# A change to a kernel

A Trainium2 kernel in raw Bass. Each change is traced through the code before it is run; then its result is given, and at the end why.

## The inputs

From the reference program:

~~~python
kernel_name = 'mk_adj_preln_d4_adj_r2_cad9c5'
~~~

The reference program's inputs, by name, type and shape:

~~~text
x: float32 [16, 512, 128]
adj: float32 [512, 512]
L0_gnn_W1: float32 [128, 128]
L0_gnn_b1: float32 [128]
L0_gnn_W2: float32 [128, 128]
L0_gnn_b2: float32 [128]
L1_gnn_Wg0: float32 [128, 128]
L1_gnn_bg0: float32 [128]
L1_gnn_Wg1: float32 [128, 128]
L1_gnn_bg1: float32 [128]
L1_gnn_Wih: float32 [4, 512, 128]
L1_gnn_Whh: float32 [4, 512, 128]
L1_gnn_bih: float32 [4, 512]
L1_gnn_bhh: float32 [4, 512]
L2_gnn_W1: float32 [256, 128]
L2_gnn_b1: float32 [256]
L2_gnn_g1: float32 [256]
L2_gnn_be1: float32 [256]
L2_gnn_W2: float32 [128, 256]
L2_gnn_b2: float32 [128]
L2_gnn_g2: float32 [128]
L2_gnn_be2: float32 [128]
L3_gnn_Wqkv: float32 [128, 384]
L3_gnn_Wo: float32 [128, 128]
~~~

## The kernel

This version passes the check below. Parts that the changes do not touch are left out, as marked.

~~~python
from contextlib import ExitStack, contextmanager
import concourse.bass as bass
from concourse import mybir
F32=mybir.dt.float32
BF16=mybir.dt.bfloat16
ALU=mybir.AluOpType
ACT=mybir.ActivationFunctionType
AX=mybir.AxisListType
P=128
N=512
NT=N//P
class Steps:
    def __init__(self, sem, base=0):
        self.sem, self.base, self.n = sem, base, 0
    def inc(self, ins):
        self.n += 1
        ins.then_inc(self.sem, 1)
    def at(self):
        return self.base + self.n
# ... lines 20 to 25 left out
        def _(pool):
            for b in (ident,ones,below,sub):
                nc.gpsimd.memset(b[:],1.0).then_inc(filled,1)
            pool.wait_ge(filled,4)
            nc.gpsimd.affine_select(out=ident[:],in_=ident[:],compare_op=ALU.is_equal,fill=0.0,base=0,pattern=[[-1,P]],channel_multiplier=1).then_inc(shaped,1)
            nc.gpsimd.affine_select(out=below[:],in_=below[:],compare_op=ALU.is_gt,fill=0.0,base=-1,pattern=[[P,NT],[-1,N]],channel_multiplier=1).then_inc(shaped,1)
            nc.gpsimd.affine_select(out=sub[:],in_=sub[:],compare_op=ALU.is_equal,fill=0.0,base=-1,pattern=[[P,NT],[-1,N]],channel_multiplier=1).then_inc(shaped,1)
            pool.wait_ge(shaped,3)
def laplacian(nc, sem, psum, ident, adj_dram, adj, adjT, deg, L):
    with ExitStack() as c:
        sb1=lambda n,s: c.enter_context(nc.sbuf_tensor(n,s,F32))
        st=sb1("lap_stats",[P,12,NT]); tmp=sb1("lap_tmp",[P,NT,N]); tmp2=sb1("lap_tmp2",[P,NT,N]); row=sb1("lap_row",[P,N])
# ... lines 38 to 41 left out
            def _(sp):
                sp.dma_start(adj[:],adj_dram.rearrange("(t p) n -> p t n",p=P)).then_inc(loaded,16)
                sp.wait_ge(loaded,16)
            @block.tensor
            def _(pe):
                pe.wait_ge(loaded,16)
                for t in range(NT):
                    for s in range(NT):
                        ins=nc.tensor.transpose(psum[t][:,s*P:(s+1)*P],adj[:,s,t*P:(t+1)*P],ident[:])
                    ins.then_inc(tr,1)
                pe.wait_ge(step,DIS)
                for t in range(NT):
                    ins=nc.tensor.matmul(psum[4][:,t*P:(t+1)*P],st[:,7,t:t+1].broadcast_to([P,P]),ident[:],start=True,stop=True)
                ins.then_inc(bc,1)
            @block.scalar
            def _(act):
                for t in range(NT):
                    act.wait_ge(tr,t+1)
                    nc.scalar.copy(adjT[:,t,:],psum[t][:]).then_inc(copied,1)
                act.wait_ge(step,5+NT)
                nc.scalar.activation(st[:,4,:],st[:,3,:],ACT.Sqrt).then_inc(rt,1)
# ... lines 63 to 65 left out
                def link(ins):
                    k.inc(ins); v.wait_ge(step,k.at())
# ... lines 68 to 146 left out
def tridiagonalise(nc, sem, psum, ident, ones, below, sub, A0, A1_, V, tau, esub):
    with ExitStack() as c:
        sb1=lambda n,s: c.enter_context(nc.sbuf_tensor(n,s,F32))
        SLOTS=2*PANEL; Y_,C_,E_,X_,Z_,PC_,D_,G_=range(8); CW=G_+2*SLOTS; ROW0=64
# ... lines 151 to 158 left out
        root=sem("root"); t2_ready=sem("twice_norm_ready"); s_ready=sem("shift_ready"); ub_ready=sem("bu_ready"); ubh_ready=sem("half_bu_ready"); kept=sem("refl_kept"); gt_copied=sem("pairs_rows_copied"); A_copied=sem("A_copied"); squares=sem("rest_squares")
# ... lines 160 to 170 left out
        Y,R,H,T2,N2_,S_,T0,Q,KAP,KAPH=range(10)
        with nc.Block() as block:
            @block.tensor
            def _(pe):
# ... lines 175 to 194 left out
                def row_selected(m, t):
                    n=4+2*pending(m)[1] if pending(m) else 4
                    lo=PC_-X_ if m>=TAIL else 0
# ... lines 198 to 273 left out
            def _(act):
                def pairs_turned(p):
                    lo=G_+SLOTS*(p%2); sl=slice(panel_block(p),NT)
# ... lines 277 to 327 left out
                def link(ins):
                    k.inc(ins); v.wait_ge(ds,k.at())
# ... lines 330 to 389 left out
                        mark("S",nc.vector.tensor_tensor(col(S_),col(T2),col(H),ALU.mult))
# ... lines 391 to 493 left out
def diagonal_rows(nc, sem, psum, ident, A_cols, esub, d, e, neg_d, neg_e2, bound, k_index):
    with ExitStack() as c:
        sb1=lambda n,s: c.enter_context(nc.sbuf_tensor(n,s,F32))
        blk=sb1("diag_blk",[P,NT,P]); dc=sb1("d_col",[P,NT]); ab=sb1("abs_de",[P,2,N]); mx=sb1("max_de",[P,2]); ki=c.enter_context(nc.sbuf_tensor("k_int",[P,NT],mybir.dt.int32))
        step=sem("diag_step"); bc=sem("diag_bc"); io=sem("diag_iota")
        with nc.Block() as block:
            @block.gpsimd
            def _(pool):
                nc.gpsimd.iota(ki[:],[[P,NT]],base=0,channel_multiplier=1).then_inc(io,1)
            @block.tensor
            def _(pe):
                pe.wait_ge(step,NT+1)
                for t in range(NT):
                    ins=nc.tensor.matmul(psum[0][:,t*P:(t+1)*P],dc[:,t:t+1].broadcast_to([P,P]),ident[:],start=True,stop=True)
                ins.then_inc(bc,1)
# ... lines 509 to 511 left out
                def link(ins):
                    k.inc(ins); v.wait_ge(step,k.at())
# ... lines 514 to 532 left out
GRID=32
# ... lines 534 to 540 left out
BLK=8
# ... lines 542 to 550 left out
def eigenvalues(nc, sem, psum, ident, neg_d, neg_e2, bound, k_index, lam, V, tau):
    with ExitStack() as c:
        sb1=lambda n,s: c.enter_context(nc.sbuf_tensor(n,s,F32))
        half_width=lambda n,s: c.enter_context(nc.sbuf_tensor(n,s,mybir.dt.bfloat16))
# ... lines 555 to 557 left out
        bias=sb1("sign_bias",[P,1]); sign=half_width("sturm_signs",[P,2,(BLK+1)*G2]); same=half_width("sign_kept",[P,2,BLK*G2]); ident_b=half_width("ident_flags",[P,P])
# ... lines 559 to 561 left out
        step=sem("sturm_step"); points=sem("points_ready"); xd_ready=sem("x_less_d_ready"); swp=sem("sturm_row"); io=sem("grid_iota"); ready=sem("products_ready"); signed=sem("signs_ready"); paired=sem("signs_paired"); squared=sem("signs_squared"); counted=sem("signs_counted"); gcount=sem("grid_counted"); gps=sem("grid_ps"); scaled=sem("neg_d_scaled"); grid_copied=sem("grid_copied"); gsum=sem("grid_summed")
        BLOCKS=N//2//BLK
# ... lines 564 to 569 left out
        with nc.Block() as block:
            @block.gpsimd
            def _(pool):
                nc.gpsimd.iota(gi[:],[[1,GRID]],base=1,channel_multiplier=GRID).then_inc(io,1)
                pool.wait_ge(factor_sb,2)
                nc.gpsimd.affine_select(out=M[0][:],in_=M[0][:],compare_op=ALU.is_gt,fill=0.0,base=0,pattern=[[0,NT],[1,P]],channel_multiplier=-1).then_inc(masked,1)
# ... lines 576 to 678 left out
            def _(v):
                k=Steps(step)
                def link(ins):
                    k.inc(ins); v.wait_ge(step,k.at())
# ... lines 683 to 686 left out
                def counts(s):
# ... lines 688 to 696 left out
                    for h in range(BLOCKS):
                        first,last=h==0,h==BLOCKS-1
# ... lines 699 to 761 left out
                    last=poly[:,0,0]; down_,up_=slice(0,GRID),slice(GRID,G2)
# ... lines 763 to 905 left out
def eigenvectors(nc, sem, psum, ident, d, e, lam, Z, Zt):
    with ExitStack() as c:
        sb1=lambda n,s: c.enter_context(nc.sbuf_tensor(n,s,F32))
# ... lines 909 to 923 left out
        with nc.Block() as block:
            @block.gpsimd
            def _(pool):
                for l in range(1,LANES):
                    h=N>>l
                    odd=lambda a: a.rearrange("p (b two h) -> p b two h",two=2,h=h)[:,:,1,:]
                    blocks=lambda a: a.rearrange("p (b h) -> p b h",h=h)
                    nc.gpsimd.tensor_copy(blocks(ecut[l-1][:,0]),odd(e[:,1:N+1])).then_inc(ecut_copied,1)
                    nc.gpsimd.tensor_copy(blocks(ecut[l-1][:,1]),odd(e[:,0:N][:,::-1])).then_inc(ecut_copied,1)
                pool.wait_ge(ecut_copied,2*(LANES-1))
                for l in range(1,LANES):
                    h=N>>l
                    nc.gpsimd.memset(ecut[l-1][:,:,h-1::h],0.0).then_inc(ecut_copied,1)
                pool.wait_ge(ecut_copied,3*(LANES-1))
# ... lines 938 to 959 left out
            def _(act):
                for j in range(NL):
                    act.wait_ge(row,ops_through(j))
                    leaf=ring[:,j%DEEP]
                    for a,l in enumerate(lanes_at(j)):
                        for dr in range(2):
                            src=leaf[:,dr,:,a*NT:(a+1)*NT].rearrange("p r g -> p g r")
# ... lines 967 to 1017 left out
def vectors_from_factors(nc, sem, psum, ident, d, e, lam, lane, cut, ecut, Z, Zt):
    with ExitStack() as c:
        sb1=lambda n,s: c.enter_context(nc.sbuf_tensor(n,s,F32))
# ... lines 1021 to 1024 left out
        step=sem("vec2_step"); io=sem("vec2_iota"); bc=sem("lam_bc"); sq=sem("norm2_ready"); rt=sem("norm_root"); zt_ready=sem("zt_ready"); zp=sem("z_ps"); hot_ready=sem("twist_ready"); hot_copied=sem("twist_copied"); swept=sem("lane_swept"); cut_swept=sem("cut_swept")
        sc=lambda j: s4[:,j,:]
        MN,MXP,NRM,Y,R,INV,ZL,RHO,VU,VAL,ACTV,REM,SGN,T0,T1=range(15)
        with nc.Block() as block:
            @block.gpsimd
            def _(pool):
                nc.gpsimd.iota(di[:],[[-1,N]],base=N,channel_multiplier=0).then_inc(io,1)
            @block.tensor
            def _(pe):
                for g in range(NT):
                    ins=nc.tensor.matmul(psum[0][:,g*P:(g+1)*P],lam[:,g:g+1].broadcast_to([P,P]),ident[:],start=True,stop=True)
                ins.then_inc(bc,1)
                pe.wait_ge(zt_ready,1)
                for t in range(NT):
                    for g in range(NT):
                        ins=nc.tensor.transpose(psum[t+1][:,g*P:(g+1)*P],Zt[:,g,t*P:(t+1)*P],ident[:])
                    ins.then_inc(zp,1)
            @block.scalar
            def _(act):
                def twist_of(l):
                    h=N>>l
                    if l>=3: act.wait_ge(cut_swept,l-2)
                    for dr in range(2):
                        for g in range(NT):
                            src=hot[:,g] if dr==0 else hot[:,g,::-1]
# ... lines 1050 to 1062 left out
                def link(ins):
                    k.inc(ins); v.wait_ge(step,k.at())
# ... lines 1065 to 1160 left out
def back_transform(nc, sem, psum, ident, V, TT, U, UT, prm, w, raw):
    with ExitStack() as c:
        sb1=lambda n,s: c.enter_context(nc.sbuf_tensor(n,s,F32))
# ... lines 1164 to 1169 left out
            def _(sp):
                load(nc,sp,ld,prm,w,raw)
# ... lines 1172 to 1193 left out
            def _(act):
                for x,b in enumerate(reversed(range(NT))):
                    act.wait_ge(vt_ps,x+1)
                    nc.scalar.copy(VT[:,b,b*P:N],TURN[x%2][:,b*P:N]).then_inc(vt_sb,1)
                for t in (1,3):
                    act.wait_ge(ut_ps,t+1)
                    nc.scalar.copy(UT[:,t,:],(psum[5],psum[6],psum[3],psum[7])[t][:]).then_inc(ut_sb,1)
                act.wait_ge(ut_sb,2)
# ... lines 1202 to 1218 left out
def symmetric_eigenvectors(nc, sem, psum, ident, ones, prm, adj, adjT, deg, U, UT, wih, whh, keep, until_arranged):
    with ExitStack() as c:
        def scope():
            stack=c.enter_context(ExitStack())
            return stack, lambda name,shape: stack.enter_context(nc.sbuf_tensor(name,shape,F32))
# ... lines 1224 to 1226 left out
        subdiagonal,sb=scope()
        esub=sb("esub",[P,N])
        masks,sb=scope()
        below=sb("below",[P,NT,N]); sub=sb("sub",[P,NT,N])
        constants(nc,sem,ident,ones,below,sub)
        laplacian(nc,sem,psum,ident,prm["adj"],adj,adjT,deg,A)
        tridiagonalise(nc,sem,psum,ident,ones,below,sub,A,U,V,tau,esub)
        masks.close()
        tables,sb=scope()
# ... lines 1236 to 1243 left out
B=16
D=128
GROUP=4
EPS=1e-5
MAX_SKIP=4
def batch(ap4, b):
    return ap4[:, :, bass.ds(b, 1), :].rearrange("p t o d -> p t (o d)")
def parameter_tensors(nc, keep, until_arranged, wih, whh):
    sb=lambda n,s: keep.enter_context(nc.sbuf_tensor(n,s,F32)); sb1=lambda n,s: until_arranged.enter_context(nc.sbuf_tensor(n,s,F32))
    w={"X":sb("x",[P,NT,B,D]),"WihT":wih,"WhhT":whh,"cols":sb("param_cols",[P,NROWS]),"L2W1T":sb("L2W1T",[P,2*P]),"L2W2T":sb("L2W2T",[P,2*P]),"gate_bias":sb("gate_bias",[P,2,16]),
       "L0_gnn_b2":sb("l0b2_row",[P,D]),"L1_gnn_bg1":sb("bg1_row",[P,D])}
    for n in ("L0_gnn_W1","L0_gnn_W2","L1_gnn_Wg0","L1_gnn_Wg1","L3_gnn_Wo"): w[n]=sb(n,[P,P])
    w["L3_gnn_Wqkv"]=sb("Wqkv",[P,3*P])
    raw={"rows":sb1("param_rows",[NROWS,P]),"lw":[sb1("wih_in",[P,16,P]),sb1("whh_in",[P,16,P])],"w1":sb1("l2w1_in",[P,2,P]),"w2":sb1("l2w2_in",[P,2*P])}
    return w,raw
def load(nc, sp, ld, prm, w, raw):
    def get(dst,src):
        sp.dma_start(dst,src).then_inc(ld,16)
    for t in range(NT):
        get(w["X"][:,t],prm["x"][:,t*P:(t+1)*P,:].rearrange("b p d -> p b d"))
    for name,(r,k) in ROWS.items():
        src=prm[name]
        src=src.rearrange("a (g j) -> (a g) j",j=P) if len(src.shape)==2 else src.rearrange("(g j) -> g j",j=P)
        get(raw["rows"][r:r+k,:],src)
# ... lines 1268 to 1271 left out
    for n in ("L0_gnn_W1","L0_gnn_W2","L1_gnn_Wg0","L1_gnn_Wg1","L3_gnn_Wo","L3_gnn_Wqkv"):
# ... lines 1273 to 1276 left out
def arrange_parameters(nc, sem, psum, ident, w, raw):
        rows,lw,w1,w2=raw["rows"],raw["lw"],raw["w1"],raw["w2"]
        tp=sem("param_ps"); ev=sem("param_done")
        with nc.Block() as block:
            @block.tensor
            def _(pe):
                for q in range(8):
                    for u in range(4):
                        ins=nc.tensor.transpose(psum[q][:,u*P:(u+1)*P],lw[q//4][:,(q%4)*4+u,:],ident[:])
                    ins.then_inc(tp,1)
                pe.wait_ge(ev,3)
                nc.tensor.transpose(psum[0][:,0:NROWS],rows[:],ident[0:NROWS,0:NROWS]).then_inc(tp,1)
                for u in range(2):
                    nc.tensor.transpose(psum[1][:,u*P:(u+1)*P],w1[:,u,:],ident[:])
                for u in range(2):
                    ins=nc.tensor.transpose(psum[1][:,(u+2)*P:(u+3)*P],w2[:,u*P:(u+1)*P],ident[:])
                ins.then_inc(tp,1)
            @block.vector
            def _(v):
                for q in range(8):
                    v.wait_ge(tp,q+1)
                    dst=(w["WihT"],w["WhhT"])[q//4][:,(q%4)*4:(q%4)*4+4,:].rearrange("p g k -> p (g k)")
                    nc.vector.tensor_scalar(dst,psum[q][:],(1.0,0.5)[q//4],None,ALU.mult).then_inc(ev,1)
                v.wait_ge(tp,9)
                nc.vector.tensor_copy(w["cols"][:],psum[0][:,0:NROWS]).then_inc(ev,1)
                v.wait_ge(tp,10)
                nc.vector.tensor_copy(w["L2W1T"][:],psum[1][:,0:2*P]).then_inc(ev,1)
                nc.vector.tensor_copy(w["L2W2T"][:],psum[1][:,2*P:4*P]).then_inc(ev,1)
                v.wait_ge(ev,11)
                nc.vector.tensor_tensor(w["gate_bias"][:,0],w["cols"][:,0:16],w["cols"][:,16:32],ALU.add).then_inc(ev,1)
                v.wait_ge(ev,12)
                nc.vector.tensor_scalar(w["gate_bias"][:,1],w["gate_bias"][:,0],0.5,None,ALU.mult).then_inc(ev,1)
                v.wait_ge(ev,13)
# ... lines 1310 to 1375 stand in the diff
    cols=w["cols"]; b1,bg0=cols[:,32:33],cols[:,42:43]
    W1,W2,b2row=w["L0_gnn_W1"],w["L0_gnn_W2"],w["L0_gnn_b2"]; Wg0,Wg1,bg1row=w["L1_gnn_Wg0"],w["L1_gnn_Wg1"],w["L1_gnn_bg1"]
    NG=B//GROUP; SP_,GC=0,1
    MEAN,DIF,VAR,Y_,Q,RS,NB=range(7)
    with ExitStack() as c:
        sb1=lambda n,s: c.enter_context(nc.sbuf_tensor(n,s,F32))
        ag=sb1("agg",[P,2,N]); hd=sb1("hid",[P,2,N]); hb=sb1("hid_raw",[P,2,N]); os=sb1("lin2",[P,NT,GROUP,D])
        bs=sb1("ln_bn",[P,2,NT,GROUP,6]); st=sb1("ln_stats",[P,2,8,NT,GROUP])
# ... lines 1384 to 1386 left out
        hid_biased=sem("hid_biased"); stats=(sem("ln_stats_0"),sem("ln_stats_1")); step=sem("ln_step"); var_ready=(sem("ln_var_0"),sem("ln_var_1")); root=(sem("ln_root_0"),sem("ln_root_1")); coef=(sem("ln_coef_0"),sem("ln_coef_1")); h_ready=(sem("h_ready_0"),sem("h_ready_1"))
        gm=sem("gm_step"); rowsum_ready=sem("gm_rowsum_ready"); rowsum_ps=sem("gm_rowsum_ps"); bias_ready=sem("gm_bias_ready"); deg_ready=sem("gm_deg_ready"); deg_root=sem("gm_deg_root"); dis_ready=sem("gm_dis_ready"); dis_ps=sem("gm_dis_ps"); row_copied=sem("gm_row_copied")
        AGG,HID,OUT,Y=psum[0:2],psum[2:4],psum[4:6],psum[6:8]
        with nc.Block() as block:
            @block.tensor
            def _(pe):
                def layer(L, g, M1, Wa, Wb, finish):
                    g4=g*GROUP
                    for s,u in order(3):
                        b=g4+u
                        if s==0:
# ... lines 1398 to 1400 left out
                            for t in range(NT):
                                ins=nc.tensor.matmul(AGG[u%2][:],H[:,t,b,:],M1[:,t,:],start=t==0,stop=t==NT-1)
# ... lines 1403 to 1416 left out
                    for j in range(NT):
                        if g4+j>=2: pe.wait_ge(y_sb[L],g4+j-1)
                        elif L==GC: pe.wait_ge(y_sb[SP_],B)
                        for t in range(NT):
                            if L==SP_:
                                ins=nc.tensor.matmul(Y[j%2][:],UT[:,t,j*P:(j+1)*P],os[:,t].rearrange("p u d -> p (u d)"),start=t==0,stop=t==NT-1)
# ... lines 1423 to 1440 left out
            def _(act):
# ... lines 1442 to 1444 left out
                def normalise(n, g, u):
                    if u==0: act.wait_ge(coef[n],g+1)
                    if n==1 and u==0: act.wait_ge(agg_ps[SP_],(g+1)*GROUP)
                    for t in range(NT):
                        nc.scalar.activation(H[:,t,g*GROUP+u,:],X[:,t,g*GROUP+u,:],ACT.Relu,bias=st[:,n,NB,t,u:u+1],scale=st[:,n,RS,t,u:u+1]).then_inc(h_ready[n],1)
# ... lines 1450 to 1492 left out
            def _(v):
                k=Steps(step)
                def link(ins):
                    k.inc(ins); v.wait_ge(step,k.at())
                def statistics(n, g, lo, hi):
                    for u in range(lo,hi):
                        for t in range(NT):
                            nc.vector.bn_stats(bs[:,n,t,u,:],X[:,t,g*GROUP+u,:]).then_inc(stats[n],1)
                def variance(n, g):
                    me,mo,ve,vo=(bs[:,n,:,:,i] for i in (1,4,2,5))
                    s=lambda i: st[:,n,i]
                    v.wait_ge(stats[n],(g+1)*GROUP*NT)
                    if g: v.wait_ge(h_ready[n],g*GROUP*NT)
                    k.inc(nc.vector.tensor_tensor(s(MEAN),me,mo,ALU.add))
                    k.inc(nc.vector.tensor_tensor(s(DIF),me,mo,ALU.subtract))
                    link(nc.vector.tensor_tensor(s(VAR),ve,vo,ALU.add))
                    k.inc(nc.vector.tensor_scalar(s(MEAN),s(MEAN),0.5,None,ALU.mult))
                    link(nc.vector.scalar_tensor_tensor(out=s(Q),in0=s(DIF),scalar=0.25*D,in1=s(DIF),op0=ALU.mult,op1=ALU.mult))
                    link(nc.vector.tensor_tensor(s(VAR),s(VAR),s(Q),ALU.add))
                    nc.vector.tensor_scalar(s(VAR),s(VAR),1.0/D,EPS,ALU.mult,ALU.add).then_inc(var_ready[n],1)
                def coefficients(n, g):
                    s=lambda i: st[:,n,i]
                    v.wait_ge(root[n],g+1); v.wait_ge(var_ready[n],g+1)
                    link(nc.vector.reciprocal(s(Q),s(Y_)))
                    link(nc.vector.tensor_tensor(s(Q),s(Q),s(VAR),ALU.mult))
                    link(nc.vector.tensor_tensor(s(Q),s(Q),s(Y_),ALU.add))
                    link(nc.vector.tensor_scalar(s(Q),s(Q),0.5,None,ALU.mult))
                    link(nc.vector.reciprocal(s(RS),s(Q)))
                    nc.vector.scalar_tensor_tensor(out=s(NB),in0=s(MEAN),scalar=-1.0,in1=s(RS),op0=ALU.mult,op1=ALU.mult).then_inc(coef[n],1)
# ... lines 1522 to 1532 left out
                for g in range(NG):
# ... lines 1534 to 1544 left out
                    for j in range(NT):
                        v.wait_ge(y_ps[SP_],g4+j+1)
                        xs=X[:,j,g4:g4+GROUP,:].rearrange("p u d -> p (u d)")
# ... lines 1548 to 1582 left out
def recurrent_layer(nc, sem, psum, HT, WihT, WhhT, gate_bias):
# ... lines 1584 to 1604 left out
    with ExitStack() as c:
        sb1=lambda n,s: c.enter_context(nc.sbuf_tensor(n,s,F32))
# ... lines 1607 to 1614 left out
        with nc.Block() as block:
            @block.gpsimd
            def _(pool):
                read_by={}
                for p,ch,s in by_phase:
                    pool.wait_ge(outd,outs_needed(p,ch))
                    if (ch%2,s) in read_by: pool.wait_ge(gates_sb,read_by[ch%2,s]+1)
                    nc.gpsimd.tensor_copy(phase(p,ch,s),nodes(p,ch,s)).then_inc(phased,1)
                    read_by[ch%2,s]=steps.index((p,ch//2,s,ch%2))
                pool.wait_ge(phased,len(by_phase))
            @block.tensor
            def _(pe):
                for n,(p,j,s,u) in enumerate(steps):
# ... lines 1628 to 1635 left out
                    pe.wait_ge(st,n-1)
# ... lines 1637 to 1639 left out
            def _(act):
                def tail(n):
                    p,j,s,u=steps[n]; w=width(p)
                    act.wait_ge(cell,n+1)
                    nc.scalar.activation(th[:,u,0:w],C[:,u,0:w],ACT.Tanh,scale=0.5).then_inc(tc,1)
                for n,(p,j,s,u) in enumerate(steps):
                    if n>=2: act.wait_ge(st,n-1)
                    for i,g in enumerate(GATES):
# ... lines 1648 to 1650 left out
                        ins=nc.scalar.activation(gt[:,u,g,0:width(p)],bank(p,u,g),ACT.Tanh,bias=gate_bias[:,0 if g==G else 1,k:k+1],scale=1.0 if g==G else 0.5)
# ... lines 1652 to 1658 left out
            def _(v):
                k=Steps(loc)
                def tail(n):
# ... lines 1662 to 1664 left out
                    nc.vector.scalar_tensor_tensor(out=h2[:,u,0:w],in0=gt[:,u,O,0:w],scalar=1.0,in1=th[:,u,0:w],op0=ALU.add,op1=ALU.mult).then_inc(st,1)
                    if s==p-1:
                        v.wait_ge(st,n+1)
                        nc.vector.tensor_scalar(nodes(p,2*j+u,s),shaped(p,h2[:,u,0:w]),0.5,None,ALU.mult).then_inc(outd,1)
                for n,(p,j,s,u) in enumerate(steps):
                    w=width(p); g_=lambda g: gt[:,u,g,0:w]
                    v.wait_ge(ig_sb,n+1)
                    if n>=2: v.wait_ge(tc,n-1)
                    if s==0:
                        nc.vector.scalar_tensor_tensor(out=C[:,u,0:w],in0=g_(I),scalar=1.0,in1=g_(G),op0=ALU.add,op1=ALU.mult).then_inc(cell,1)
                    else:
                        k.inc(nc.vector.scalar_tensor_tensor(out=ia[:,u,0:w],in0=g_(I),scalar=1.0,in1=g_(G),op0=ALU.add,op1=ALU.mult))
                        v.wait_ge(f_sb,forgets[n])
                        k.inc(nc.vector.scalar_tensor_tensor(out=fa[:,u,0:w],in0=g_(F_),scalar=1.0,in1=C[:,u,0:w],op0=ALU.add,op1=ALU.mult))
                        v.wait_ge(loc,k.at())
                        nc.vector.scalar_tensor_tensor(out=C[:,u,0:w],in0=fa[:,u,0:w],scalar=0.5,in1=ia[:,u,0:w],op0=ALU.mult,op1=ALU.add).then_inc(cell,1)
# ... lines 1681 to 1717 stand in the diff
        def coefficients(tag, lo, hi, stats):
            step=sem("bnc_step"+tag); rt=sem("bnc_root"+tag); vr=sem("bnc_var"+tag)
            g0,b0=(35,37) if lo==0 else (40,41)
            n=hi-lo
            VAR,Y,R,Z,RS=(co[:,i,lo:hi] for i in range(5))
            with nc.Block() as block:
                @block.scalar
                def _(act):
                    act.wait_ge(vr,1)
                    nc.scalar.activation(Y,VAR,ACT.Sqrt).then_inc(rt,1)
                @block.vector
                def _(v):
                    k=Steps(step)
                    def link(ins):
                        k.inc(ins); v.wait_ge(step,k.at())
                    for i in range(lo,hi):
                        link(nc.vector.bn_aggr(ag[:,i,:],stats[i-lo]))
                    nc.vector.tensor_scalar(VAR,ag[:,lo:hi,1],EPS,None,ALU.add).then_inc(vr,1)
                    v.wait_ge(vr,1); v.wait_ge(rt,1)
                    link(nc.vector.reciprocal(R,Y))
                    link(nc.vector.tensor_tensor(R,R,VAR,ALU.mult))
                    link(nc.vector.tensor_tensor(R,R,Y,ALU.add))
                    link(nc.vector.tensor_scalar(R,R,0.5,None,ALU.mult))
                    link(nc.vector.reciprocal(RS,R))
                    link(nc.vector.tensor_tensor(scl[:,lo:hi],RS,cols[:,g0:g0+n],ALU.mult))
                    link(nc.vector.tensor_tensor(Z,ag[:,lo:hi,0],scl[:,lo:hi],ALU.mult))
                    link(nc.vector.tensor_tensor(bia[:,lo:hi],cols[:,b0:b0+n],Z,ALU.subtract))
        with ExitStack() as c2:
            sb2=lambda n,s: c2.enter_context(nc.sbuf_tensor(n,s,F32))
            a=sb2("bn_agg",[P,2,N]); bs=sb2("ln_bn_2",[P,2,NT,GROUP,6]); ls=sb2("ln_stats_2",[P,2,8,NT,GROUP])
            MEAN,DIF,VAR_,Y_,Q,RS_,NB=range(7)
            tps=sem("bn0_turned_ps"); added=sem("bn0_added"); stats=sem("bn0_ln_stats"); step=sem("bn0_ln_step"); var_ready=sem("bn0_ln_var"); root=sem("bn0_ln_root"); coef=sem("bn0_ln_coef"); h_ready=sem("bn0_h_ready")
            aps=sem("bn1_agg_ps"); asb=sem("bn1_agg_sb"); pps=sem("bn1_ps"); psb=sem("bn1_sb"); sts=sem("bn1_stats")
            TURN,AGG,PRE=psum[0:2],psum[2:4],psum[4:8]
# ... lines 1752 to 1754 left out
            with nc.Block() as block:
                @block.tensor
                def _(pe):
                    def turned(b):
                        if b>=2: pe.wait_ge(added,b-1)
                        for t in range(NT):
                            ins=nc.tensor.transpose(TURN[b%2][:,t*P:(t+1)*P],HT[:,b,t*P:(t+1)*P],ident[:])
                        ins.then_inc(tps,1)
                    def first_linear(b):
                        pe.wait_ge(asb,b+1)
                        if b>=2: pe.wait_ge(psb,2*(b-1))
                        for f in range(2):
                            nc.tensor.matmul(PRE[2*(b%2)+f][:],W1T[:,f*P:(f+1)*P],a[:,b%2],start=True,stop=True).then_inc(pps,1)
# ... lines 1768 to 1778 left out
                def _(act):
# ... lines 1780 to 1782 left out
                    def normalise(b):
                        g,u=divmod(b,GROUP)
                        act.wait_ge(coef,g+1)
                        for t in range(NT):
                            nc.scalar.activation(H[:,t,b,:],X[:,t,b,:],ACT.Relu,bias=ls[:,g%2,NB,t,u:u+1],scale=ls[:,g%2,RS_,t,u:u+1]).then_inc(h_ready,1)
# ... lines 1788 to 1805 left out
                def _(v):
                    k=Steps(step)
                    def link(ins):
                        k.inc(ins); v.wait_ge(step,k.at())
                    def add(b):
                        g,u=divmod(b,GROUP)
                        v.wait_ge(tps,b+1)
                        xs=X[:,:,b,:]
                        nc.vector.tensor_tensor(xs,xs,TURN[b%2][:].rearrange("p (t d) -> p t d",t=NT),ALU.add).then_inc(added,1)
                        v.wait_ge(added,b+1)
                        for t in range(NT):
                            nc.vector.bn_stats(bs[:,g%2,t,u,:],X[:,t,b,:]).then_inc(stats,1)
                    def variance(g):
                        me,mo,ve,vo=(bs[:,g%2,:,:,i] for i in (1,4,2,5))
                        s=lambda i: ls[:,g%2,i]
                        v.wait_ge(stats,(g+1)*GROUP*NT)
# ... lines 1822 to 1828 left out
                        nc.vector.tensor_scalar(s(VAR_),s(VAR_),1.0/D,EPS,ALU.mult,ALU.add).then_inc(var_ready,1)
                    def coefs(g):
                        s=lambda i: ls[:,g%2,i]
                        v.wait_ge(root,g+1); v.wait_ge(var_ready,g+1)
                        link(nc.vector.reciprocal(s(Q),s(Y_)))
                        link(nc.vector.tensor_tensor(s(Q),s(Q),s(VAR_),ALU.mult))
                        link(nc.vector.tensor_tensor(s(Q),s(Q),s(Y_),ALU.add))
                        link(nc.vector.tensor_scalar(s(Q),s(Q),0.5,None,ALU.mult))
                        link(nc.vector.reciprocal(s(RS_),s(Q)))
                        nc.vector.scalar_tensor_tensor(out=s(NB),in0=s(MEAN),scalar=-1.0,in1=s(RS_),op0=ALU.mult,op1=ALU.mult).then_inc(coef,1)
                    def pre_stats(b):
                        for f in range(2):
                            v.wait_ge(psb,2*b+f+1)
                            nc.vector.bn_stats(st1[:,f,b,:],Pm[f][:,b,:]).then_inc(sts,1)
                    for b in range(GROUP): add(b)
                    variance(0); coefs(0)
                    for b in range(B):
                        g,i=divmod(b,GROUP)
                        for q in ahead(b): add(q)
                        if g+1<B//GROUP and i==1: variance(g+1)
# ... lines 1849 to 1852 left out
        coefficients("1",0,2,[st1[:,0],st1[:,1]])
        with ExitStack() as c2:
            r=c2.enter_context(nc.sbuf_tensor("bn_relu",[P,2,2,N],F32))
            rel=sem("bn2_relu"); ops=sem("bn2_ps"); osb=sem("bn2_sb"); sts=sem("bn2_stats")
            with nc.Block() as block:
                @block.scalar
                def _(act):
                    for j in range(0,B//2):
                        for u in range(2):
                            act.wait_ge(ops,j*2)
                            for f in range(2):
                                nc.scalar.activation(r[:,u,f],Pm[f][:,j*2+u,:],ACT.Relu,bias=bia[:,f:f+1],scale=scl[:,f:f+1]).then_inc(rel,1)
                @block.tensor
                def _(pe):
                    for j in range(0,B//2):
                        for u in range(2):
                            pe.wait_ge(rel,j*4+(2*u+2)); pe.wait_ge(osb,j*2)
                            for f in range(2):
                                ins=nc.tensor.matmul(psum[u][:],W2T[:,f*P:(f+1)*P],r[:,u,f],start=f==0,stop=f==1)
                            ins.then_inc(ops,1)
                @block.vector
                def _(v):
                    for j in range(0,B//2):
                        for u in range(2):
                            v.wait_ge(ops,j*2+(u+1))
                            nc.vector.tensor_scalar(HQ[:,bass.ds(j*2+u,1),:].rearrange("p o n -> p (o n)"),psum[u][:],cols[:,39:40],None,ALU.add).then_inc(osb,1)
                        for u in range(2):
                            v.wait_ge(osb,j*2+(u+1))
# ... lines 1881 to 1894 stand in the diff
        w=lambda t: (t+1)*P
        scores_ps=lambda n: psum[2+n%2]
        turned_ps=lambda n: psum[5+n%2]
        z_ps=lambda b: psum[(4,7)[b%2]]
        with nc.Block() as block:
            @block.gpsimd
            def _(pool):
                nc.gpsimd.affine_select(out=am[:],in_=adj[:],compare_op=ALU.is_ge,fill=-1e30,base=0,pattern=[[P,NT],[-1,N]],channel_multiplier=1).then_inc(S["mask"],1)
            @block.tensor
# ... lines 1904 to 1909 stand in the diff
                def project(b):
                    pe.wait_ge(S["hT_sb"],b+1)
                    nc.tensor.matmul(psum[1][:],Wqk[:],hT[:,b%2],start=True,stop=True).then_inc(S["g_ps"],1)
                    for t in range(NT):
                        ins=nc.tensor.matmul(psum[0][:,t*P:(t+1)*P],hT[:,b%2,t*P:(t+1)*P],Wvo[:],start=True,stop=True)
                    ins.then_inc(S["vo_ps"],1)
                def scores(n):
                    b,t=divmod(n,NT)
                    if n>=2: pe.wait_ge(S["s_sb"],n-1)
                    if t==0: pe.wait_ge(S["g_sb"],b+1)
                    nc.tensor.matmul(scores_ps(n)[:,0:w(t)],gT[:,b%2,t*P:(t+1)*P],hT[:,b%2,0:w(t)],start=True,stop=True).then_inc(S["s_ps"],1)
                def turn(n):
                    t=n%NT
                    if n>=2: pe.wait_ge(S["pT_sb"],n-1)
                    pe.wait_ge(S["probs"],n+1)
                    for s in range(t+1):
                        ins=nc.tensor.transpose(turned_ps(n)[:,s*P:(s+1)*P],pr[:,n%3,s*P:(s+1)*P],ident[:])
                    ins.then_inc(S["pT_ps"],1)
                def weigh(n):
                    b,t=divmod(n,NT)
                    if t==0:
                        pe.wait_ge(S["vo_sb"],b+1)
                        if b>=2: pe.wait_ge(S["added"],(b-1)*NT)
                    pe.wait_ge(S["pT_sb"],n+1)
                    for s in range(t+1):
                        ins=nc.tensor.matmul(z_ps(b)[:,t*P:(t+1)*P],pT[:,n%3,s*P:(s+1)*P],vo[:,b%3,s*P:(s+1)*P],start=s==0,stop=s==t)
                    ins.then_inc(S["z_ps"],1)
                for i in range(3):
                    ins=nc.tensor.transpose(psum[2][:,i*P:(i+1)*P],Wqkv[:,i*P:(i+1)*P],ident[:])
                ins.then_inc(S["wT_ps"],1)
                features(0)
                pe.wait_ge(S["wT_sb"],1)
                nc.tensor.matmul(psum[3][:,0:P],wT[:,0:P],wT[:,P:2*P],start=True,stop=True)
                nc.tensor.matmul(psum[3][:,P:2*P],wT[:,2*P:3*P],Wo[:],start=True,stop=True).then_inc(S["w2_ps"],1)
                pe.wait_ge(S["w2_sb"],2)
# ... lines 1945 to 1947 left out
                    if n<TILES: scores(n)
                    if t==0 and b+1<B: features(b+1)
                    if t==2 and b+1<B: project(b+1)
                    if n>=4: weigh(n-4)
                    if 0<=n-2<TILES: turn(n-2)
            @block.scalar
            def _(act):
                def features(b):
# ... lines 1956 to 1962 stand in the diff
                        act.wait_ge(S["least"],n+1)
# ... lines 1964 to 1969 stand in the diff
                        if m>=3: act.wait_ge(S["z_ps"],m-2)
                        nc.scalar.copy(pT[:,m%3,0:w(m%NT)],turned_ps(m)[:,0:w(m%NT)]).then_inc(S["pT_sb"],1)
            @block.vector
            def _(v):
                def projections(b):
                    v.wait_ge(S["g_ps"],b+1)
                    if b>=2: v.wait_ge(S["s_ps"],(b-1)*NT)
                    nc.vector.tensor_copy(gT[:,b%2],psum[1][:]).then_inc(S["g_sb"],1)
                    v.wait_ge(S["vo_ps"],b+1)
                    if b>=3: v.wait_ge(S["z_ps"],(b-2)*NT)
                    nc.vector.tensor_copy(vo[:,b%3],psum[0][:]).then_inc(S["vo_sb"],1)
                def add(b):
                    v.wait_ge(S["probs"],(b+1)*NT)
                    nc.vector.reciprocal(inv[:,b],total[:,b]).then_inc(S["inv"],1)
                    v.wait_ge(S["inv"],b+1); v.wait_ge(S["z_ps"],(b+1)*NT)
                    for t in range(NT):
                        nc.vector.scalar_tensor_tensor(out=X[:,t,b,:],in0=z_ps(b)[:,t*P:(t+1)*P],scalar=inv[:,b,t:t+1],in1=X[:,t,b,:],op0=ALU.mult,op1=ALU.add).then_inc(S["added"],1)
                v.wait_ge(S["wT_ps"],1)
                nc.vector.tensor_copy(wT[:],psum[2][:,0:3*P]).then_inc(S["wT_sb"],1)
                v.wait_ge(S["w2_ps"],1)
                nc.vector.tensor_scalar(Wqk[:],psum[3][:,0:P],-SCALE,None,ALU.mult).then_inc(S["w2_sb"],1)
                nc.vector.tensor_copy(Wvo[:],psum[3][:,P:2*P]).then_inc(S["w2_sb"],1)
                projections(0)
                v.wait_ge(S["mask"],1)
                for n in range(TILES+5):
                    b,t=divmod(n,NT)
                    if n<TILES:
                        v.wait_ge(S["s_ps"],n+1)
                        if n>=3: v.wait_ge(S["probs"],n-2)
                        nc.vector.scalar_tensor_tensor(out=masked[:,n%3,0:w(t)],in0=am[:,t,0:w(t)],scalar=-1.0,in1=scores_ps(n)[:,0:w(t)],op0=ALU.mult,op1=ALU.add).then_inc(S["s_sb"],1)
                        v.wait_ge(S["s_sb"],n+1)
                        nc.vector.tensor_reduce(least[:,b,t:t+1],masked[:,n%3,0:w(t)],AX.X,ALU.min).then_inc(S["least"],1)
                    if t==2 and b+1<B: projections(b+1)
                    if t==0 and b>=2: add(b-2)
                v.wait_ge(S["added"],TILES)
            @block.sync
            def _(sp):
                for b in range(B):
                    sp.wait_ge(S["added"],(b+1)*NT)
                    sp.dma_start(out[b:b+1,:,:].rearrange("o (t p) d -> p (o t) d",p=P),X[:,:,b,:]).then_inc(S["stored"],16)
                sp.wait_ge(S["stored"],16*B)
# ... lines 2011 to 2013 left out
    def sem(name):
        made.append(nc.alloc_semaphore(name=name)); return made[-1]
# ... lines 2016 to 2019 left out
def build(nc, args, out):
    with ExitStack() as c:
        sb=lambda n,s: c.enter_context(nc.sbuf_tensor(n,s,F32))
        psum=[c.enter_context(nc.psum_tensor(f"ps{i}",[P,512],F32)) for i in range(8)]
        ident=sb("ident",[P,P]); ones=sb("ones",[P,P]); deg=sb("deg",[P,NT])
        adj=sb("adj",[P,NT,N]); adjT=sb("adjT",[P,NT,N]); U=sb("U",[P,NT,N]); UT=sb("UT",[P,NT,N])
        wih=sb("WihT",[P,16,P]); whh=sb("WhhT",[P,16,P])
        until_arranged=ExitStack()
        with semaphores(nc) as sem:
            w,raw=symmetric_eigenvectors(nc,sem,psum,ident,ones,args,adj,adjT,deg,U,UT,wih,whh,c,until_arranged)
        parts=ExitStack(); sem=parts.enter_context(semaphores(nc))
        arrange_parameters(nc,sem,psum,ident,w,raw)
# ... lines 2032 to 2046 stand in the diff
    import numpy as _np
    import concourse.bacc as _bacc
    from concourse.bass_utils import run_bass_kernel_spmd as _run
    nc=_bacc.Bacc("TRN2",target_bir_lowering=False,num_devices=1)
    arrays,args={},{}
    for n in _INS:
        a=_np.ascontiguousarray(inputs[n])
        arrays[f"in_{n}_dram"]=a
        args[n]=nc.dram_tensor(f"in_{n}_dram",a.shape,mybir.dt.from_np(a.dtype),kind="ExternalInput").ap()
    out=nc.dram_tensor("out_0_dram",(B,N,D),F32,kind="ExternalOutput").ap()
# ... lines 2057 to 2059 left out
~~~

## The check

Each version is built for the chip and then run in the instruction-level simulator with its race detector on. The run must end, and the outputs must be finite and agree with the reference within bounds. A version can fail by a data race, a semaphore race, a deadlock, NaN or inf, wrong values, a read of memory that it has not written, or a refusal by the build. The simulator fills memory that was never written with NaN and refuses most reads of bytes that still belong to an earlier tile.

## Change 1, to the kernel above

~~~diff
--- before.py
+++ after.py
@@ -1310,66 +1310,6 @@
 ROWS={"L1_gnn_bih":(0,16),"L1_gnn_bhh":(16,16),"L0_gnn_b1":(32,1),"L2_gnn_b1":(33,2),"L2_gnn_g1":(35,2),"L2_gnn_be1":(37,2),"L2_gnn_b2":(39,1),"L2_gnn_g2":(40,1),"L2_gnn_be2":(41,1),"L1_gnn_bg0":(42,1)}
 NROWS=43
 NLOADS=NT+len(ROWS)+4+6+2
-def layernorm_relu(nc, sem, tag, X, H):
-    with ExitStack() as c:
-        sb1=lambda n,s: c.enter_context(nc.sbuf_tensor(n+tag,s,F32))
-        bs=sb1("ln_bn",[P,NT,B,6]); st=sb1("ln_stats",[P,8,NT,B])
-        stats=sem("ln_stats"+tag); step=sem("ln_step"+tag); vr=sem("ln_var"+tag); rt=sem("ln_root"+tag); co=sem("ln_coef"+tag); ou=sem("ln_out"+tag); last=sem("ln_last"+tag)
-        MEAN,DIF,VAR,Y,Q,RS,NB=range(7)
-        ACT_T=NT-1
-        with nc.Block() as block:
-            @block.vector
-            def _(v):
-                k=Steps(step); n=Steps(stats)
-                def link(ins):
-                    k.inc(ins); v.wait_ge(step,k.at())
-                def statistics(t):
-                    for b in range(B):
-                        n.inc(nc.vector.bn_stats(bs[:,t,b,:],X[:,t,b,:]))
-                def variance(t):
-                    me,mo,ve,vo=(bs[:,t,:,i] for i in (1,4,2,5))
-                    s=lambda i: st[:,i,t,:]
-                    v.wait_ge(stats,(t+1)*B)
-                    k.inc(nc.vector.tensor_tensor(s(MEAN),me,mo,ALU.add))
-                    k.inc(nc.vector.tensor_tensor(s(DIF),me,mo,ALU.subtract))
-                    link(nc.vector.tensor_tensor(s(VAR),ve,vo,ALU.add))
-                    k.inc(nc.vector.tensor_scalar(s(MEAN),s(MEAN),0.5,None,ALU.mult))
-                    link(nc.vector.scalar_tensor_tensor(out=s(Q),in0=s(DIF),scalar=0.25*D,in1=s(DIF),op0=ALU.mult,op1=ALU.mult))
-                    link(nc.vector.tensor_tensor(s(VAR),s(VAR),s(Q),ALU.add))
-                    nc.vector.tensor_scalar(s(VAR),s(VAR),1.0/D,EPS,ALU.mult,ALU.add).then_inc(vr,1)
-                def coefficients(t):
-                    s=lambda i: st[:,i,t,:]
-                    v.wait_ge(rt,t+1); v.wait_ge(vr,t+1)
-                    link(nc.vector.reciprocal(s(Q),s(Y)))
-                    link(nc.vector.tensor_tensor(s(Q),s(Q),s(VAR),ALU.mult))
-                    link(nc.vector.tensor_tensor(s(Q),s(Q),s(Y),ALU.add))
-                    link(nc.vector.tensor_scalar(s(Q),s(Q),0.5,None,ALU.mult))
-                    link(nc.vector.reciprocal(s(RS),s(Q)))
-                    nc.vector.scalar_tensor_tensor(out=s(NB),in0=s(MEAN),scalar=-1.0,in1=s(RS),op0=ALU.mult,op1=ALU.mult).then_inc(co,1)
-                statistics(0); variance(0)
-                statistics(1); coefficients(0); variance(1)
-                statistics(2); coefficients(1); variance(2)
-                statistics(3); coefficients(2); variance(3)
-                t=ACT_T
-                link(nc.vector.tensor_tensor(H[:,t],X[:,t],st[:,MEAN,t,:].unsqueeze(2).broadcast_to([P,B,D]),ALU.subtract))
-                coefficients(3)
-                link(nc.vector.tensor_tensor(H[:,t],H[:,t],st[:,RS,t,:].unsqueeze(2).broadcast_to([P,B,D]),ALU.mult))
-                nc.vector.tensor_scalar(H[:,t],H[:,t],0.0,None,ALU.max).then_inc(last,1)
-                v.wait_ge(last,1)
-            @block.scalar
-            def _(act):
-                def root(t):
-                    act.wait_ge(vr,t+1)
-                    nc.scalar.activation(st[:,Y,t,:],st[:,VAR,t,:],ACT.Sqrt).then_inc(rt,1)
-                def normalise(t, lo, hi):
-                    act.wait_ge(co,t+1)
-                    for b in range(lo,hi):
-                        nc.scalar.activation(H[:,t,b,:],X[:,t,b,:],ACT.Relu,bias=st[:,NB,t,b:b+1],scale=st[:,RS,t,b:b+1]).then_inc(ou,1)
-                root(0); root(1)
-                normalise(0,0,B//2); root(2); normalise(0,B//2,B)
-                normalise(1,0,B//2); root(3); normalise(1,B//2,B)
-                normalise(2,0,B)
-                act.wait_ge(ou,ACT_T*B)
 def order(stages):
     return [(s,u) for slot in range(GROUP+stages-1) for s in reversed(range(stages)) for u in [slot-s] if 0<=u<GROUP]
 def graph_layers(nc, sem, psum, X, H, U, UT, adj, adjT, deg, w, ones, ident, AhT, bias1, HT):
@@ -1681,37 +1621,63 @@
                     if n: tail(n-1)
                 tail(len(steps)-1)
                 v.wait_ge(st,len(steps))
-def add_transposed(nc, sem, tag, psum, ident, HT, X, scale=None, bias=None):
+def add_transposed(nc, sem, tag, psum, ident, HT, X, st, scale, bias):
     with ExitStack() as c:
         sb1=lambda n,s: c.enter_context(nc.sbuf_tensor(n+tag,s,F32))
-        q=sb1("ht_in",[P,2,N])
+        q=sb1("ht_in",[P,3,N]); bs=sb1("ln_bn",[P,NT,B,6])
         stg=sem("ht_staged"+tag); tp=sem("ht_ps"+tag); ad=sem("ht_added"+tag)
+        stats=sem("ln_stats"+tag); step=sem("ln_step"+tag); vr=sem("ln_var"+tag); rt=sem("ln_root"+tag); co=sem("ln_coef"+tag)
+        MEAN,DIF,VAR,Y,Q,RS,NB=(st[:,i] for i in range(7))
         with nc.Block() as block:
             @block.scalar
             def _(act):
-                with act.Fori(0,B//2) as j:
-                    for u in range(2):
-                        act.wait_ge(tp,j*2)
-                        src=HT[:,bass.ds(j*2+u,1),:].rearrange("p o n -> p (o n)")
-                        if scale is None: nc.scalar.copy(q[:,u],src).then_inc(stg,1)
-                        else: nc.scalar.activation(q[:,u],src,ACT.Identity,bias=bias,scale=scale).then_inc(stg,1)
+                for b in range(B):
+                    if b>=3: act.wait_ge(tp,b-2)
+                    nc.scalar.activation(q[:,b%3],HT[:,b,:],ACT.Identity,bias=bias,scale=scale).then_inc(stg,1)
+                act.wait_ge(vr,1)
+                nc.scalar.activation(Y,VAR,ACT.Sqrt).then_inc(rt,1)
             @block.tensor
             def _(pe):
-                with pe.Fori(0,B//2) as j:
-                    for u in range(2):
-                        pe.wait_ge(stg,j*2+(u+1)); pe.wait_ge(ad,j*2)
-                        for t in range(NT):
-                            ins=nc.tensor.transpose(psum[u][:,t*P:(t+1)*P],q[:,u,t*P:(t+1)*P],ident[:])
-                        ins.then_inc(tp,1)
+                for b in range(B):
+                    pe.wait_ge(stg,b+1)
+                    if b>=3: pe.wait_ge(ad,b-2)
+                    for t in range(NT):
+                        ins=nc.tensor.transpose(psum[b%3][:,t*P:(t+1)*P],q[:,b%3,t*P:(t+1)*P],ident[:])
+                    ins.then_inc(tp,1)
             @block.vector
             def _(v):
-                with v.Fori(0,B//2) as j:
-                    for u in range(2):
-                        v.wait_ge(tp,j*2+(u+1))
-                        xs=batch(X,j*2+u)
-                        nc.vector.tensor_tensor(xs,xs,psum[u][:].rearrange("p (t d) -> p t d",t=NT),ALU.add).then_inc(ad,1)
-                v.wait_ge(ad,B)
-def batchnorm_layers(nc, sem, psum, ident, HT, H, HQ, AhT, W1T, W2T, cols, X):
+                k=Steps(step)
+                def link(ins):
+                    k.inc(ins); v.wait_ge(step,k.at())
+                def statistics(b):
+                    v.wait_ge(ad,b+1)
+                    for t in range(NT):
+                        nc.vector.bn_stats(bs[:,t,b,:],X[:,t,b,:]).then_inc(stats,1)
+                for b in range(B):
+                    v.wait_ge(tp,b+1)
+                    xs=batch(X,b)
+                    nc.vector.tensor_tensor(xs,xs,psum[b%3][:].rearrange("p (t d) -> p t d",t=NT),ALU.add).then_inc(ad,1)
+                    if b: statistics(b-1)
+                statistics(B-1)
+                v.wait_ge(stats,B*NT)
+                me,mo,ve,vo=(bs[:,:,:,i] for i in (1,4,2,5))
+                k.inc(nc.vector.tensor_tensor(DIF,me,mo,ALU.subtract))
+                k.inc(nc.vector.tensor_tensor(VAR,ve,vo,ALU.add))
+                k.inc(nc.vector.tensor_tensor(MEAN,me,mo,ALU.add))
+                v.wait_ge(step,k.at())
+                link(nc.vector.scalar_tensor_tensor(out=Q,in0=DIF,scalar=0.25*D,in1=DIF,op0=ALU.mult,op1=ALU.mult))
+                link(nc.vector.tensor_tensor(VAR,VAR,Q,ALU.add))
+                nc.vector.tensor_scalar(VAR,VAR,1.0/D,EPS,ALU.mult,ALU.add).then_inc(vr,1)
+                k.inc(nc.vector.tensor_scalar(MEAN,MEAN,0.5,None,ALU.mult))
+                v.wait_ge(rt,1); v.wait_ge(vr,1)
+                link(nc.vector.reciprocal(Q,Y))
+                link(nc.vector.tensor_tensor(Q,Q,VAR,ALU.mult))
+                link(nc.vector.tensor_tensor(Q,Q,Y,ALU.add))
+                link(nc.vector.tensor_scalar(Q,Q,0.5,None,ALU.mult))
+                link(nc.vector.reciprocal(RS,Q))
+                nc.vector.scalar_tensor_tensor(out=NB,in0=MEAN,scalar=-1.0,in1=RS,op0=ALU.mult,op1=ALU.mult).then_inc(co,1)
+                v.wait_ge(co,1)
+def batchnorm_layers(nc, sem, psum, ident, HT, H, HQ, AhT, W1T, W2T, cols, X, st):
     with ExitStack() as c:
         sb1=lambda n,s: c.enter_context(nc.sbuf_tensor(n,s,F32))
         Pm=[HT,sb1("pre1",[P,B,N])]; st1=sb1("bn_stats1",[P,2,B,6]); st2=sb1("bn_stats2",[P,B,6]); ag=sb1("bn_aggr",[P,3,2]); co=sb1("bn_coef",[P,8,3]); scl=sb1("bn_scale",[P,3]); bia=sb1("bn_bias",[P,3])
@@ -1881,14 +1847,14 @@
                             nc.vector.bn_stats(st2[:,bass.ds(j*2+u,1),:].rearrange("p o n -> p (o n)"),HQ[:,bass.ds(j*2+u,1),:].rearrange("p o n -> p (o n)")).then_inc(sts,1)
                     v.wait_ge(sts,B)
         coefficients("2",2,3,[st2[:]])
-        add_transposed(nc,sem,"_bn",psum,ident,HQ,X,scale=scl[:,2:3],bias=bia[:,2:3])
-def attention(nc, sem, psum, ident, adj, H, Wqkv, Wo, X, out):
+        add_transposed(nc,sem,"_bn",psum,ident,HQ,X,st,scale=scl[:,2:3],bias=bia[:,2:3])
+def attention(nc, sem, psum, ident, adj, H, st, Wqkv, Wo, X, out):
     with ExitStack() as c:
         sb1=lambda n,s: c.enter_context(nc.sbuf_tensor(n,s,F32))
         am=sb1("adj_causal",[P,NT,N]); wT=sb1("att_wT",[P,3*P]); Wqk=sb1("att_Wqk",[P,P]); Wvo=sb1("att_Wvo",[P,P])
         hT=sb1("att_hT",[P,2,N]); gT=sb1("att_gT",[P,2,N]); vo=sb1("att_vo",[P,3,N]); masked=sb1("att_masked",[P,3,N]); pr=sb1("att_probs",[P,3,N]); pT=sb1("att_probsT",[P,3,N])
         least=sb1("att_least",[P,B,NT]); total=sb1("att_total",[P,B,NT]); inv=sb1("att_inv",[P,B,NT])
-        names=("mask","wT_ps","wT_sb","w2_ps","w2_sb","hT_ps","hT_sb","g_ps","g_sb","vo_ps","vo_sb","s_ps","s_sb","least","probs","pT_ps","pT_sb","z_ps","inv","added","stored")
+        names=("mask","wT_ps","wT_sb","w2_ps","w2_sb","hT_ps","hT_sb","g_ps","g_sb","vo_ps","vo_sb","s_ps","s_sb","least","probs","pT_ps","pT_sb","z_ps","inv","added","stored","normed")
         S={n:sem("att_"+n) for n in names}
         SCALE=float(D)**-0.5
         TILES=B*NT
@@ -1904,6 +1870,7 @@
             def _(pe):
                 def features(b):
                     if b: pe.wait_ge(S["vo_sb"],b)
+                    pe.wait_ge(S["normed"],(b+1)*NT)
                     for t in range(NT):
                         ins=nc.tensor.transpose(psum[0][:,t*P:(t+1)*P],H[:,t,b,:],ident[:])
                     ins.then_inc(S["hT_ps"],1)
@@ -1956,7 +1923,11 @@
                     act.wait_ge(S["hT_ps"],b+1)
                     if b>=2: act.wait_ge(S["s_ps"],(b-1)*NT)
                     nc.scalar.copy(hT[:,b%2],psum[0][:]).then_inc(S["hT_sb"],1)
+                def normalise(b, t):
+                    nc.scalar.activation(H[:,t,b,:],X[:,t,b,:],ACT.Relu,bias=st[:,6,t,b:b+1],scale=st[:,5,t,b:b+1]).then_inc(S["normed"],1)
+                for t in range(NT): normalise(0,t)
                 features(0)
+                for t in range(NT): normalise(1,t)
                 for n in range(TILES+2):
                     b,t=divmod(n,NT)
                     if n<TILES:
@@ -1964,6 +1935,7 @@
                         if n>=3: act.wait_ge(S["pT_ps"],n-2)
                         nc.scalar.activation(pr[:,n%3,0:w(t)],masked[:,n%3,0:w(t)],ACT.Exp,bias=least[:,b,t:t+1],scale=-1.0,accum_out=total[:,b,t:t+1]).then_inc(S["probs"],1)
                     if t==0 and b+1<B: features(b+1)
+                    if b+2<B: normalise(b+2,t)
                     m=n-2
                     if m>=0:
                         act.wait_ge(S["pT_ps"],m+1)
@@ -2032,15 +2004,14 @@
         until_arranged.close()
         X=w["X"]; H=sb("h",[P,NT,B,D]); cols=w["cols"]
         HTf=H[:].rearrange("p t b d -> p (t b d)").rearrange("p (b n) -> p b n",n=N)
-        AhT,bias1=U,sb("bias1",[P,N])
+        AhT,bias1=U,sb("bias1",[P,N]); st=bias1[:,0:7*NT*B].rearrange("p (s t b) -> p s t b",s=7,t=NT)
         with ExitStack() as c2:
             HT=c2.enter_context(nc.sbuf_tensor("h_features",[P,B,N],F32))
             graph_layers(nc,sem,psum,X,H,U,UT,adj,adjT,deg,w,ones,ident,AhT,bias1,HT)
             recurrent_layer(nc,sem,psum,HT,w["WihT"],w["WhhT"],w["gate_bias"])
             parts.close(); sem=parts.enter_context(semaphores(nc))
-            batchnorm_layers(nc,sem,psum,ident,HT,H,HTf,AhT,w["L2W1T"],w["L2W2T"],cols,X)
-        layernorm_relu(nc,sem,"_3",X,H)
-        attention(nc,sem,psum,ident,adj,H,w["L3_gnn_Wqkv"],w["L3_gnn_Wo"],X,out)
+            batchnorm_layers(nc,sem,psum,ident,HT,H,HTf,AhT,w["L2W1T"],w["L2W2T"],cols,X,st)
+        attention(nc,sem,psum,ident,adj,H,st,w["L3_gnn_Wqkv"],w["L3_gnn_Wo"],X,out)
         parts.close()
 _INS=['x','adj','L0_gnn_W1','L0_gnn_b1','L0_gnn_W2','L0_gnn_b2','L1_gnn_Wg0','L1_gnn_bg0','L1_gnn_Wg1','L1_gnn_bg1','L1_gnn_Wih','L1_gnn_Whh','L1_gnn_bih','L1_gnn_bhh','L2_gnn_W1','L2_gnn_b1','L2_gnn_g1','L2_gnn_be1','L2_gnn_W2','L2_gnn_b2','L2_gnn_g2','L2_gnn_be2','L3_gnn_Wqkv','L3_gnn_Wo']
 def kernel(**inputs):
~~~

### Trace

1. The diff, hunk by hunk.
 - `layernorm_relu` is removed, with its seven semaphores, `ln_bn` and `ln_stats` buffers and its block.
 - `add_transposed` is rewritten. `q` goes to [P,3,N], `bs` [P,NT,B,6] is new, PSUM banks 0 to 2 are used, and semaphores `stats`, `step`, `vr`, `rt`, `co` are added. Static loops over `b` replace `Fori`. The layer norm coefficients go to `st`.
 - `batchnorm_layers` takes `st` and passes it on.
 - `attention` takes `st` and adds semaphore `normed`. PE `features` gains a wait, and the scalar engine gains `normalise`, which writes `H` from `X`.
 - The build function makes `st` a view of `bias1` and changes both calls.

2. Arguments and names. `batchnorm_layers(...,cols,X,st)` matches its signature. `attention(nc,sem,psum,ident,adj,H,st,...)` matches too. The printed call of `add_transposed` gives `X,st,scale=,bias=`. With tag `_bn` the buffers are `ht_in_bn` and `ln_bn_bn`, distinct from the printed `ln_bn_2`. Semaphores: seven go with the layer norm, five plus one come, so the sum falls by one.

3. The view `st`. `bias1` is [P,512]; 7*4*16 = 448 columns are taken and rearranged to [P,7,4,16], so it fits. Does anyone still use `bias1`? It is passed to `graph_layers` only; neither `recurrent_layer` nor `batchnorm_layers` receives it. It belongs to the outer stack, so it outlives `c2` and is live in `attention`. Every slot 0 to 6 is written in `add_transposed` before use (step 7). The reuse is clean.

4. Space. `add_transposed` holds 3*512*4 = 6144 B plus 4*16*6*4 = 1536 B, together 7680 B. It is called at the indentation of `coefficients("2",...)`, outside the `c2` stack that held `bn_relu` at 2*2*512*4 = 8192 B. The new peak there is below that earlier peak of the same function. `attention` adds no buffer.

5. The ring in `add_transposed`.
 - Scalar: b=0,1,2 have no wait. At b=3 `act.wait_ge(tp,b-2)` is `tp`>=1, batch 0 transposed, which frees `q[:,0]`. At b=15 it is `tp`>=13, batch 12, and 12%3 = 15%3 = 0.
 - PE: `pe.wait_ge(stg,b+1)` guards the read of `q`. At b=3 `ad`>=1 means the add of batch 0 has read bank 0. At b=8 it is `ad`>=6, batch 5, and both are slot 2. At b=15 it is `ad`>=13.
 - The increment sits on the last of four transposes. The Trainium skill's TensorE page says matmuls finish in program order, so `tp` = b+1 covers all four.
 - Could PE and vector meet in a bank? With three banks, PE enters a bank only after the add three batches back has completed. Cycle: the chain stg, tp, ad starts with no wait and each wait looks three back, so it progresses.

6. Statistics. After the add of batch b comes `statistics(b-1)`, with `v.wait_ge(ad,b)`. For b=1 that is `ad`>=1: add 0 has landed in `X` before `bn_stats` reads it. Add 1 may still run, on other bytes of `X`. Could the increment of add 1 meet that wait first? All `ad` increments come from the vector queue, which the PSUM page calls strict FIFO, and they are monotone; add 0 counts first. The tail call waits for `ad`>=16. The total is 16*4 = 64 = `B*NT`, and `v.wait_ge(stats,B*NT)` precedes the reads of `bs`.

7. Coefficients.
 - `DIF`, `VAR`, `MEAN` raise `step` to 3, and it is waited for. Q from `DIF` is step 4, `VAR+Q` step 5, both linked. The in-place `VAR` scale raises `vr`.
 - `MEAN*0.5` raises `step` to 6 with no immediate wait. Is it complete before `NB` reads it? The linked `reciprocal(Q,Y)` waits for `step`>=7, which needs all seven increments, so it is.
 - Scalar waits for `vr`, takes Sqrt of `VAR` into `Y`, raises `rt`; vector waits for both `rt` and `vr`. Scalar reaches this after its 16 copies, which do not depend on it, so there is no cycle.
 - `reciprocal(Q,Y)` overwrites Q after the linked `VAR+Q` that read it. The Newton steps are linked, `RS` is linked, `NB` raises `co`, and vector waits for it before leaving.
 - The formula equals the removed one: (ve+vo+0.25*D*dif^2)/D + EPS, mean = half the sum, NB = -MEAN*RS. Operands are [P,4,16] fp32 in SBUF with a strided `bs` view of matching shape.

8. Leaving the block. Scalar's `q` reads of `HQ` are covered by stg, tp and the vector waits; PE's last transposes by `tp`; Sqrt by `rt`. So vector's final wait on `co` stands after all work of the block. The next block starts after it, as `H` passed from layer norm to attention through a block end before.

9. `H` aliases `HQ` through `HTf`. `normalise` writes `H[:,t,b,:]`, which overwrites raw batch norm data. Is any of it still needed? The last reader is the scalar activation in `add_transposed`, completed by step 8. Nothing in `attention` reads `HQ`.

10. `normed` counts. Scalar issues `normalise(0,0..3)`, giving 4, then `features(0)`. PE `features(0)` waits for `(0+1)*NT` = 4, so it starts and raises `hT_ps`. Scalar copies, then issues `normalise(1)`, giving 8. At n=0 PE `features(1)` waits for 8: met. At n=0 to 3 scalar issues `normalise(2,t)`, giving 12, which PE needs at n=4. Middle, n=28 (b=7): PE needs (8+1)*4 = 36; scalar issued batch 8 at n=24 to 27 (b+2 = 8), total 36. Last: `features(15)` at n=56 needs 64, issued at n=52 to 55. For b=14 the guard `b+2<B` stops.

11. Can scalar block before supplying? Scalar `features(b+1)` at n=4b waits for `hT_ps`>=b+2, which needs `normed`>=(b+2)*4. Those come from `normalise(b+1)`, issued in the four preceding iterations or before the loop. The new `normalise` instructions themselves contain no waits.

12. `X` races. `normalise(b)` reads `X[:,t,b,:]`; vector `add(b)` writes the same bytes. `add(b)` waits for `probs`>=(b+1)*NT and `z_ps`>=(b+1)*NT. PE weighs batch b only after `features(b)` passed `normed`>=(b+1)*NT in its own queue, so the read completed before those counts rise. Adds at earlier batches touch other columns, and the output DMA only reads `X`. Ordered.

13. PE reads `H[:,t,b,:]` after `normed` covers that batch, and no later write hits that batch. The scalar operands are `st[:,6,...]` = NB as bias and `st[:,5,...]` = RS as scale, [P,1], matching slots NB=6 and RS=5. Relu(X*RS+NB) is the removed formula, and the fourth node tile's subtract-multiply-max gives the same function.

14. `batch(X,b)` and `HT[:,b,:]` now use Python integers; `bass.ds(j*2+u,1)` already takes integers in the bn2 loops. The tensor add has only one PSUM input, legal on the vector engine.

15. Weighing. No fault was found. The riskiest access is `normalise` reading `X` while vector updates it in place; `pe.wait_ge(S["normed"],(b+1)*NT)` followed by `v.wait_ge(...S["z_ps"],(b+1)*NT)` closes it. Second is reuse of `bias1`, closed by its absence from the later calls. Left-out attention lines hold only loop heads near the change. The forecast is a pass.

Verdict before the run: it passes the check (chance of passing: 91 in 100).

### Result

The version passed the check. It also gave the right result on a Trainium2 chip.

## Why change 1 passed

A near version was refused by the build:

~~~text
AssertionError: ran out of SBUF while allocating tensor input (dt.float32[128, 2, 512]); need 4096B, have 3840B (base=225504, top=229344)
  line 2028, in kernel: build(nc,args,out)
  line 2011, in build: recurrent_layer(nc,sem,psum,HT,w["WihT"],w["WhhT"],w["gate_bias"])
  line 1549, in recurrent_layer: gt=sb1("gates",[P,2,4,N]); C=sb1("cell2",[P,2,N]); th=sb1("tanh_c",[P,2,N]); h2=sb1("state2",[P,2,N]); fa=sb1("forget",[P,2,N]); ia=sb1("input",[P,2,N])
  line 1546, in <lambda>: sb1=lambda n,s: c.enter_context(nc.sbuf_tensor(n,s,F32))
~~~

From that version to this one:

~~~diff
--- before.py
+++ after.py
@@ -1848,5 +1848,5 @@
                     v.wait_ge(sts,B)
         coefficients("2",2,3,[st2[:]])
-        add_transposed(nc,sem,"_bn",psum,ident,HQ,X,scale=scl[:,2:3],bias=bia[:,2:3])
+        add_transposed(nc,sem,"_bn",psum,ident,HQ,X,st,scale=scl[:,2:3],bias=bia[:,2:3])
 def attention(nc, sem, psum, ident, adj, H, st, Wqkv, Wo, X, out):
     with ExitStack() as c:
@@ -2005,5 +2005,5 @@
         X=w["X"]; H=sb("h",[P,NT,B,D]); cols=w["cols"]
         HTf=H[:].rearrange("p t b d -> p (t b d)").rearrange("p (b n) -> p b n",n=N)
-        AhT,bias1=U,sb("bias1",[P,N]); st=sb("ln_stats_3",[P,7,NT,B])
+        AhT,bias1=U,sb("bias1",[P,N]); st=bias1[:,0:7*NT*B].rearrange("p (s t b) -> p s t b",s=7,t=NT)
         with ExitStack() as c2:
             HT=c2.enter_context(nc.sbuf_tensor("h_features",[P,B,N],F32))
~~~

It passes because the coefficients get storage without a new tensor. `st` needs 7*4*16 = 448 columns; `bias1` has 512. Of the printed calls only `graph_layers` takes `bias1`, so the coefficients, written later in `add_transposed`, displace nothing live.

The line that could most easily have broken is the `st=` line. In the near version it was `st=sb("ln_stats_3",[P,7,NT,B])`, 448*4 = 1792 B per partition, taken before `recurrent_layer` and held until the end. The message shows that function, while allocating `input`, needing 4096 B with 3840 B left (229344 - 225504), short by 256 B. Without the 1792 B the same point has 5632 B, leaving 1536 B after `input`. The other line that differs mends a separate fault: the near version's call of `add_transposed` left out the required `st`, but the build stopped in `recurrent_layer` before it reached that call. The rule comes from the message: tensors open together must end below the top.

Other risks close too. `normalise` reads `X` before `add(b)` overwrites it: PE passes `pe.wait_ge(S["normed"],(b+1)*NT)` before weighing batch b, and `add(b)` waits for that batch's `z_ps`. The three slots of `q` and the three PSUM banks are reused only after `tp` and `ad` reach `b-2`.

The trace in hindsight. The forecast was right. No step's conclusion is false, but step 5's "each wait looks three back" is loose: only the reuse waits on `tp` and `ad` at `b-2` do, while `pe.wait_ge(stg,b+1)` and `v.wait_ge(tp,b+1)` wait for the same batch. Step 3 decided it: 448 of 512 columns, and no later reader of `bias1` in the printed calls. It argued only aliasing and lifetime; step 4 compared 7680 B with 8192 B inside `batchnorm_layers` and never reached `recurrent_layer`, where the near version was 256 B short. So the space risk was avoided by the view rather than weighed. Steps 5 to 7 and 10 recount correctly, among them 64 statistics and `normed` 36 at n=28. Step 15's remark that left-out attention lines "hold only loop heads near the change" is a guess. The run settles, for this version, the ordering of `normed` and the reuse of `bias1`, on the simulator and the chip.

To carry over. When a change adds a small tensor that stays open across later functions, add its bytes to the fullest point reached while it is open; when it reuses an older buffer instead, check that no later call reads the old contents.
